# A change to a kernel

A Trainium2 kernel in raw Bass. Each change is traced through the code before it is run; then its result is given, and at the end why.

## The inputs

From the reference program:

~~~python
kernel_name = 'mk_prb_d2_jaxref_r8_6e8930'
~~~

The reference program's inputs, by name, type and shape:

~~~text
L0_attn_x: float32 [4, 512, 128]
L0_attn_wq: float32 [128, 128]
L0_attn_wk: float32 [128, 128]
L0_attn_wv: float32 [128, 128]
L0_attn_wa: float32 [128, 256]
L0_attn_wg: float32 [128, 128]
L0_attn_wo: float32 [128, 128]
L0_attn_rms_scale: float32 [128]
L0_ffn_wqkv: float32 [24, 128]
L0_ffn_w1: float32 [8, 704, 128]
L0_ffn_w2: float32 [8, 128, 352]
L1_attn_A_log: float32 [128, 16]
L1_attn_B_mat: float32 [128, 16]
L1_attn_C_mat: float32 [128, 16]
L1_attn_D_vec: float32 [128]
L1_attn_W_dt: float32 [128, 128]
L1_attn_b_dt: float32 [128]
L1_ffn_router_w: float32 [128, 64]
L1_ffn_router_b: float32 [64]
L1_ffn_w1: float32 [64, 128, 32]
L1_ffn_b1: float32 [64, 32]
L1_ffn_w2: float32 [64, 32, 128]
L1_ffn_b2: float32 [64, 128]
L1_ffn_sw1: float32 [2, 128, 256]
L1_ffn_sb1: float32 [2, 256]
L1_ffn_sw2: float32 [2, 256, 128]
L1_ffn_sb2: float32 [2, 128]
~~~

## The kernel

This version passes the check below. Parts that the changes do not touch are left out, as marked.

~~~python
import math
from contextlib import ExitStack
import concourse.bass as bass
from concourse import mybir
ALU = mybir.AluOpType
ACT = mybir.ActivationFunctionType
AX = mybir.AxisListType.X
F32 = mybir.dt.float32
F32R = mybir.dt.float32r
BF16 = mybir.dt.bfloat16
P = 128
TB = 512
ROUND_TURN = 1.5 * 2.0 ** 10
ROUND_INT = 1.5 * 2.0 ** 23
V_RMS, V_D, V_BDT, V_SB2, V_SB1, V_B1 = 0, 1, 2, 3, 5, 9
N_VEC = 25
class Chain:
    def __init__(self, eng, sem, at=0):
        self.eng, self.sem, self.base, self.n = eng, sem, at, 0
    def __call__(self, ins):
        ins.then_inc(self.sem, 1)
        self.n += 1
        self.wait()
    def wait(self):
        self.eng.wait_ge(self.sem, self.base + self.n)
def program(nc, x, wq, wk, wv, wa, wg, wo, rms_scale, wqkv, w1, w2, A_log, B_mat, C_mat, D_vec, W_dt, b_dt,
            router_w, router_b, rw1, rb1, rw2, rb2, sw1, sb1, sw2, sb2, out):
    NB, T, D = x.shape
    NTOK = NB * T
    NT = NTOK // P
    TPB = TB // P
    E0, F2, _ = w1.shape
    F = F2 // 2
    FT = [(s, min(P, F - s)) for s in range(0, F, P)]
    NF = len(FT)
# ... lines 36 to 39 left out
    ES, _, HS = sw1.shape
# ... lines 41 to 47 left out
    with ExitStack() as ctx:
        def sb(name, shape, dt=F32):
            return ctx.enter_context(nc.sbuf_tensor(name, shape, dt))
        def sem(name):
            return ctx.enter_context(nc.semaphore(name))
        ident = sb("ident", [P, P])
        sel = sb("sel", [P, NG * P], BF16)
        earlier = sb("earlier", [P, E0, E0])
        ones = sb("ones", [P, TB])
        half_pi = sb("half_pi", [P, 1])
# ... lines 58 to 95 left out
        score0 = sb("score0", [P, NT, E0])
        e_raw1 = [sb(f"e_raw1_{j}", [P, 2 * NF, P]) for j in range(2)]
        e_raw2 = [sb(f"e_raw2_{j}", [P, F]) for j in range(2)]
# ... lines 99 to 109 stand in the diff
        win_t = sb("win_t", [P, NTOK])
        cwt = sb("cwt", [P, TB])
        cw_b2 = sb("cw_b2", [E1, 2, TB])
        cw_hm = sb("cw_hm", [P, NTOK], BF16)
        cw_l = sb("cw_l", [P, NTOK], BF16)
        cw_mid = sb("cw_mid", [P, TB], BF16)
        g_raw1 = [sb(f"g_raw1_{j}", [P, GE, H1]) for j in range(2)]
# ... lines 117 to 123 stand in the diff
        g_in = [sem(f"g_in{j}") for j in range(2)]
        g_w2_in = [sem(f"g_w2_in{j}") for j in range(2)]
        dve_own, act_own, pool_own = sem("dve_own"), sem("act_own"), sem("pool_own")
        out_done = sem("out_done")
        consts_ready = sem("consts_ready")
        var_ready, root_ready = sem("var_ready"), sem("root_ready")
        tok_ready = sem("tok_ready")
        small_turned, small_copied = sem("small_turned"), sem("small_copied")
        weights_split = sem("weights_split")
# ... lines 133 to 139 stand in the diff
        u_ready = sem("u_ready")
        dt_made, sp_exp, sp_poly, win_ready = sem("dt_made"), sem("sp_exp"), sem("sp_poly"), sem("win_ready")
        logits_made, r1_arg, r1_exp = sem("logits_made"), sem("r1_arg"), sem("r1_exp")
        cw_ready, cw_turned, cw_copied, cw_split = sem("cw_ready"), sem("cw_turned"), sem("cw_copied"), sem("cw_split")
        sh_made, sh_silu, sh_used, b2_used = sem("sh_made"), sem("sh_silu"), sem("sh_used"), sem("b2_used")
        g_split, h_made, cwx_made = sem("g_split"), sem("h_made"), sem("cwx_made")
        tanh_done, c1_done, hid_done, g_out = sem("tanh_done"), sem("c1_done"), sem("hid_done"), sem("g_out")
        decay_ready, scanned, weighted, y_added = sem("decay_ready"), sem("scanned"), sem("weighted"), sem("y_added")
        y_done, sum_ready, sum_turned, x2_ready = (
            sem("y_done"), sem("sum_ready"), sem("sum_turned"), sem("x2_ready"))
# ... lines 150 to 153 left out
        def blk(buf, b):
            return buf[:, b * TB:(b + 1) * TB]
        act_passed, pool_passed = sem("act_passed"), sem("pool_passed")
        NBLK = NB
# ... lines 158 to 175 stand in the diff
            def load_expert(e, j):
                for half in range(2):
                    r0 = half * F
                    sp.dma_start(e_raw1[j][:, half * NF:half * NF + 2, :],
                                 w1[e, r0:r0 + 2 * P, :].rearrange("... (c p) d -> ... p c d", p=P)
                                 ).then_inc(e_in[j], 16)
                    sp.dma_start(e_raw1[j][0:FT[2][1], half * NF + 2, :],
                                 w1[e, r0 + 2 * P:r0 + F, :]).then_inc(e_in[j], 16)
                sp.dma_start(e_raw2[j][:, :], w2[e, :, :]).then_inc(e_in[j], 16)
# ... lines 185 to 193 left out
            for b in range(NB):
                sp.dma_start(res[:, b * TPB:(b + 1) * TPB, :], x_v[:, b * TPB:(b + 1) * TPB, :]).then_inc(x_in[b], 16)
                if b == 0:
                    sp.dma_start(turn_raw[0:3 * E0, 0, :], wqkv).then_inc(turn_in, 16)
                    sp.dma_start(turn_raw[:, 1, :], W_dt).then_inc(turn_in, 16)
                    sp.dma_start(vec_raw[V_RMS:V_RMS + 1, :], row(rms_scale)).then_inc(turn_in, 16)
                    sp.dma_start(vec_raw[V_D:V_D + 1, :], row(D_vec)).then_inc(turn_in, 16)
                    sp.dma_start(vec_raw[V_BDT:V_BDT + 1, :], row(b_dt)).then_inc(turn_in, 16)
                    sp.dma_start(vec_raw[V_SB2:V_SB2 + ES, :], sb2).then_inc(turn_in, 16)
# ... lines 203 to 207 left out
            for n, w in enumerate((wk, wv, None, None, wg, wq)):
                if w is not None:
                    sp.dma_start(proj_raw[:, n, :], w).then_inc(proj_in, 16)
            sp.dma_start(proj_raw[:, 2:4, :], wa.rearrange("d (c h) -> d c h", h=P)).then_inc(proj_in, 16)
            sp.dma_start(wo_sb[:, :], wo).then_inc(proj_in, 16)
            load_expert(1, 1)
            sp.dma_start(rout_raw[:, :], router_w).then_inc(late_in, 16)
            sp.dma_start(rbias[:, :], row(router_b).to_broadcast([P, E1])).then_inc(late_in, 16)
            sp.dma_start(sw1_raw[:, :, :], sw1.rearrange("e d h -> d e h")).then_inc(late_in, 16)
            sp.dma_start(sw2_sb[:, :, :], sw2.rearrange("e (c h) d -> h (e c) d", h=P)).then_inc(late_in, 16)
            sp.dma_start(b2_sb[:, :], rb2).then_inc(late_in, 16)
            for n, w in enumerate((A_log, B_mat, C_mat)):
                sp.dma_start(ssm_raw[:, n, :], w).then_inc(late_in, 16)
# ... lines 221 to 232 stand in the diff
                    load_group_w1(i * GPI + GPI + j, j)
                for j in range(GPI):
                    sp.wait_ge(g_out, i * GSTEPS + (j + 1) * NBLK + 2)
                    load_group_w2(i * GPI + GPI + j, j)
            for b in range(NB):
                sp.wait_ge(x2_ready, b + 1)
                sp.dma_start(out_v[:, b * TPB:(b + 1) * TPB, :], res[:, b * TPB:(b + 1) * TPB, :]
                             ).then_inc(out_done, 16)
            sp.wait_ge(out_done, 16 * NB)
        @block.gpsimd
        def _(pool):
            own = Chain(pool, pool_own)
            own(pool.memset(ident[:, :], 0.0))
            own(pool.affine_select(out=ident[:, :], in_=ident[:, :], compare_op=ALU.not_equal, fill=1.0,
                                   base=0, pattern=[[-1, P]], channel_multiplier=1))
            pool.nop().then_inc(consts_ready, 1)
            own(pool.memset(earlier[:, :, :], 0.0))
            own(pool.affine_select(out=earlier[:, :, :], in_=earlier[:, :, :], compare_op=ALU.is_ge, fill=1.0,
# ... lines 251 to 256 stand in the diff
                own(pool.tensor_tensor(lo, src, hi.bitcast(F32), ALU.subtract))
            pool.wait_ge(proj_in, 16 * 6)
            split(proj_raw[:, :, :], proj_hi[:, :, :], proj_lo[:, :, :])
            pool.nop().then_inc(weights_split, 1)
            own(pool.memset(sel[:, :], 0.0))
            sel_v = sel[:, :].rearrange("p (c h) -> p c h", h=H1)
            for first in (0, E1):
# ... lines 264 to 269 stand in the diff
            own(pool.tensor_tensor(ssm_cb[:, :], ssm_raw[:, 1, :], ssm_raw[:, 2, :], ALU.mult))
            pool.nop().then_inc(weights_split, 1)
            def split_group(j):
                split(g_raw1[j][:, :, :].rearrange("p e h -> p (e h)"), g_hi[j][:, :], g_lo[j][:, :])
                pool.nop().then_inc(g_split, 1)
# ... lines 275 to 280 stand in the diff
                own(pool.tensor_scalar(p[:, :], e[:, :], -1.0 / 4, 1.0 / 3, ALU.mult, ALU.add))
                own(pool.tensor_tensor(p[:, :], p[:, :], e[:, :], ALU.mult))
                own(pool.tensor_scalar(p[:, :], p[:, :], 1.0, -1.0 / 2, ALU.mult, ALU.add))
                own(pool.tensor_tensor(p[:, :], p[:, :], e[:, :], ALU.mult))
                own(pool.tensor_scalar(p[:, :], p[:, :], 1.0, 1.0, ALU.mult, ALU.add))
                own(pool.tensor_tensor(p[:, :], p[:, :], e[:, :], ALU.mult))
# ... lines 287 to 293 stand in the diff
                    j, tb = divmod(s, NBLK)
                    pool.wait_ge(weighted, i * GSTEPS + s + 1 + RING)
                    pool.nop().then_inc(pool_passed, 1)
                    own(pool.tensor_tensor(blk(y_t, tb), blk(y_t, tb), term_ring[s % 2][:, :], ALU.add))
                    pool.nop().then_inc(y_added, 1)
                    if s % NBLK == NBLK - 1 and not last:
                        pool.wait_ge(g_in[j], i * 16 + 32)
                        pool.wait_ge(h_made, i * GSTEPS + (j + 1) * NBLK)
                        own_split(own, j)
            def own_split(own, j):
                src = g_raw1[j][:, :, :].rearrange("p e h -> p (e h)")
                pool.nop().then_inc(pool_passed, 1)
                own(pool.tensor_scalar(g_hi[j][:, :], src, 1.0, 0.0, ALU.mult, ALU.add))
                own(pool.tensor_tensor(g_lo[j][:, :], src, g_hi[j][:, :].bitcast(F32), ALU.subtract))
                pool.nop().then_inc(g_split, 1)
            pool.nop().then_inc(y_added, 2)
            with pool.Fori(0, NG // GPI - 1) as i:
                turn(i, False)
            turn(NG // GPI - 1, True)
            pool.nop().then_inc(y_done, 1)
        @block.scalar
        def _(act):
            act.wait_ge(var_ready, 1)
            act.activation(nrm[:, 1, :], nrm[:, 0, :], ACT.Sqrt).then_inc(root_ready, 1)
            act.wait_ge(var_ready, 2)
            act.activation(nrm[:, 4, :], nrm[:, 3, :], ACT.Sqrt).then_inc(root_ready, 1)
# ... lines 320 to 343 stand in the diff
                    act.activation(pair[:, :, :], pair[:, :, :], ACT.Exp).then_inc(r0_exp, 1)
                else:
# ... lines 346 to 410 stand in the diff
            for b in range(NBLK):
                e, l, _ = softplus_bufs[b]
                act.wait_ge(dt_made, b + 1)
                own(act.activation(blk(dt_t, b), ps[4 + b][:, :], ACT.Identity, bias=vec_t[:, V_BDT:V_BDT + 1]))
                own(act.activation(e[:, :], blk(dt_t, b), ACT.Abs))
                own(act.activation(e[:, :], e[:, :], ACT.Exp, scale=-1.0))
                own(act.activation(l[:, :], e[:, :], ACT.Ln, bias=1.0))
                act.nop().then_inc(sp_exp, 1)
            for c in range(NSH * NBLK):
                k, tb = divmod(c, NBLK)
# ... lines 421 to 426 left out
                act.activation(hid[:, c % 2, 2, :], ps[2 + c % 2][:, :], ACT.Silu,
                               bias=vec_t[:, V_SB1 + k:V_SB1 + k + 1]).then_inc(sh_silu, 1)
# ... lines 429 to 436 left out
            def decay(i, s):
                act.wait_ge(scanned, i * GSTEPS + s + 1)
                act.nop().then_inc(act_passed, 1)
                act.activation(decay_ring[s % RING][:, :], blk(dt_t, s % NBLK), ACT.Exp,
                               scale=ssm_a[:, bass.ds(i * GPI + s // NBLK, 1)]).then_inc(decay_ready, 1)
            def group_turn(i, last):
                for s in range(GSTEPS):
# ... lines 444 to 447 left out
                    act.activation(sil[:, s % 2, :], ps[s % 2][:, :], ACT.Tanh, scale=0.5,
                                   bias=b1_half[:, bass.ds(g, 1)]).then_inc(tanh_done, 1)
# ... lines 450 to 456 left out
                    act.activation(term_ring[s % 2][:, :], state_ring[s % RING][:, :], ACT.Copy,
                                   scale=ssm_cb[:, bass.ds(g, 1)]).then_inc(weighted, 1)
# ... lines 459 to 465 left out
        def _(dve):
# ... lines 467 to 493 left out
            for t in range(NT):
                dve.tensor_scalar(xr_tok[:, t, :], res[:, t, :], mv[:, t, 0:1], nrm[:, 5, t:t + 1],
                                  ALU.subtract, ALU.mult).then_inc(tok_ready, 1)
# ... lines 497 to 504 left out
            own(dve.tensor_tensor(sb2_sum[:, :], vec_t[:, V_SB2:V_SB2 + 1], vec_t[:, V_SB2 + 1:V_SB2 + 2], ALU.add))
            dve.nop().then_inc(small_copied, 1)
            for b in range(NBLK):
                dve.wait_ge(hi_ready, b + 1)
                dve.tensor_tensor(blk(xn_lo, b), ps[b][:, :], blk(xn_hi, b).bitcast(F32), ALU.subtract
                                  ).then_inc(lo_ready, 1)
            dve.wait_ge(qkv_made, 1)
            own(dve.tensor_copy(qkv[:, :, :].rearrange("p t c -> p (t c)"), ps[0][:, 0:NT * 3 * E0]))
            dve.nop().then_inc(qkv_copied, 1)
            for b in range(NBLK):
# ... lines 515 to 527 stand in the diff
                return a[:, :, None, :].to_broadcast([P, NT, E0, E0])
            pr = pair[:, :, :].rearrange("p t (e j) -> p t e j", j=E0)
            pr2 = pair2[:, :, :].rearrange("p t (e j) -> p t e j", j=E0)
# ... lines 531 to 534 left out
            own(dve.tensor_tensor(pr, pr, over_e(den), ALU.subtract))
            dve.nop().then_inc(r0_arg, 1)
# ... lines 537 to 544 left out
            dve.wait_ge(consts_ready, 2)
# ... lines 546 to 550 left out
            own(dve.tensor_tensor(ex, lg, rrow[:, 0, :, None].to_broadcast([P, NT, E0]), ALU.subtract))
            dve.nop().then_inc(r0_arg, 1)
            dve.wait_ge(r0_exp, 2)
            own(dve.tensor_tensor(ex, ex, rank, ALU.mult))
            own(dve.tensor_reduce(rrow[:, 1, :], ex, AX, ALU.add))
            own(dve.reciprocal(rrow[:, 2, :], rrow[:, 1, :]))
            own(dve.tensor_tensor(score0[:, :, :], ex, rrow[:, 2, :, None].to_broadcast([P, NT, E0]), ALU.mult))
            dve.nop().then_inc(gated, 2)
            dve.nop().then_inc(o_added, 2)
# ... lines 560 to 624 stand in the diff
                        r = res[:, bass.ds(i * TPB, TPB), :].rearrange("p t d -> p (t d)")
                        att(dve.tensor_tensor(r, r, ps[6][:, :], ALU.add))
                def add_output(o):
                    j, tb = divmod(o, NBLK)
                    dve.wait_ge(o_made, i * OUTS + o + 3)
                    dve.wait_ge(o_added, i * OUTS + o + 1)
                    for n in range(TPB):
                        t = tb * TPB + n
                        ins = dve.scalar_tensor_tensor(
                            res[:, t, :], ps[4 + o % 2][:, n * P:(n + 1) * P],
                            score0[:, t, bass.ds(i * EPI + j, 1)], res[:, t, :], ALU.mult, ALU.add)
                    ins.then_inc(o_added, 1)
                for s in range(STEPS):
                    tb, ft = divmod(s % (NBLK * NF), NF)
                    M = FT[ft][1]
                    dve.wait_ge(g_made, i * STEPS + s + 1)
                    dve.wait_ge(silu_done, i * STEPS + s + 3)
                    dve.wait_ge(o_made, i * OUTS + s // NF + 1)
                    dve.tensor_tensor(hid[0:M, tb % 2, ft, :], sil[0:M, s % 2, :], ps[2 + s % 2][0:M, :],
                                      ALU.mult).then_inc(gated, 1)
# ... lines 645 to 654 stand in the diff
            own.wait()
            norm_stats(1)
            dve.wait_ge(root_ready, 3)
            own(dve.reciprocal(nrm[:, 2, :], nrm[:, 1, :]))
            for t in range(NT):
                dve.tensor_scalar(xn_tok[:, t, :], res[:, t, :], mv[:, t, 0:1], nrm[:, 2, t:t + 1],
                                  ALU.subtract, ALU.mult).then_inc(tok_ready, 1)
            for b in range(NBLK):
                dve.wait_ge(u_ready, b + 1)
                own(dve.tensor_copy(blk(xn_hi, b), blk(u_t, b)))
                dve.nop().then_inc(hi_ready, 1)
# ... lines 666 to 750 left out
            for b in range(NBLK):
                dve.wait_ge(sum_turned, b + 1)
                r = res[:, b * TPB:(b + 1) * TPB, :].rearrange("p t d -> p (t d)")
                dve.tensor_tensor(r, r, ps[b][:, :], ALU.add).then_inc(x2_ready, 1)
        @block.tensor
        def _(pe):
            pe.wait_ge(consts_ready, 1)
# ... lines 758 to 760 left out
            pe.transpose(ps[7][:, 2 * P:3 * P], turn_raw[:, 1, :], ident[:, :]).then_inc(small_turned, 1)
            def turn_tiles(src, bank, first):
                for t in range(NT):
                    pe.wait_ge(tok_ready, first + t + 1)
                    ins = pe.transpose(ps[bank + t // TPB][:, (t % TPB) * P:(t % TPB + 1) * P], src[:, t, :], ident[:, :])
                    if t % TPB == TPB - 1:
                        ins.then_inc(turned, 1)
# ... lines 768 to 772 left out
            for t in range(NT):
                ins = product(pe, ps[0][:, t * 3 * E0:(t + 1) * 3 * E0],
# ... lines 775 to 806 stand in the diff
                pe.wait_ge(gated, i * STEPS + s + 1)
                product(pe, ps[2 + s % 2][0:m, :], e_hi[j][:, F + f0:F + f0 + m], e_lo[j][:, F + f0:F + f0 + m],
# ... lines 809 to 814 stand in the diff
                    for ft, (f0, m) in enumerate(FT):
                        ins = pe.matmul(ps[4 + o % 2][:, n * P:(n + 1) * P],
# ... lines 817 to 823 stand in the diff
                def act_step(n):
# ... lines 825 to 867 stand in the diff
                    ins.then_inc(att_pe, 1)
            pe.wait_ge(weights_split, 1)
            pe.wait_ge(qkv_copied, 1)
            pe.nop().then_inc(o_made, 2)
            AHEAD = 2
            for s in range(AHEAD):
# ... lines 874 to 880 stand in the diff
                        hidden(i + 1, s + AHEAD - STEPS)
                    if s % NF == NF - 1:
                        output(i, s // NF)
            with pe.Fori(0, NB - 1) as i:
                turn(i, False)
            turn(NB - 1, True)
# ... lines 887 to 894 left out
            for t in range(NT):
                ins = product(pe, ps[t // 8][:, (t % 8) * E1:(t % 8 + 1) * E1],
                              xn_hi[:, t * P:(t + 1) * P], xn_lo[:, t * P:(t + 1) * P], rout_hi[:, :], rout_lo[:, :])
                if t % 8 == 7:
                    ins.then_inc(logits_made, 1)
            def shared_in(c):
                k, tb = divmod(c, NBLK)
# ... lines 902 to 906 left out
            def shared_out(c):
                k, tb = divmod(c, NBLK)
# ... lines 909 to 919 left out
            for b in range(NBLK):
# ... lines 921 to 923 left out
                for n in range(TPB):
                    ins = pe.transpose(ps[b % 2][:, n * P:(n + 1) * P], xn_tok[:, b * TPB + n, :], ident[:, :])
# ... lines 926 to 931 left out
            def expert_in(i, s):
                j, tb = divmod(s, NBLK)
# ... lines 934 to 942 left out
            def expert_out(i, s, last):
                j, tb = divmod(s, NBLK)
# ... lines 945 to 962 left out
            for b in range(NBLK):
                pe.wait_ge(sum_ready, b + 1)
                for n in range(TPB):
                    ins = pe.transpose(ps[b][:, n * P:(n + 1) * P], y_t[:, b * TB + n * P:b * TB + (n + 1) * P],
# ... lines 967 to 989 left out
~~~

## The check

Each version is built for the chip and then run in the instruction-level simulator with its race detector on. The run must end, and the outputs must be finite and agree with the reference within bounds. A version can fail by a data race, a semaphore race, a deadlock, NaN or inf, wrong values, a read of memory that it has not written, or a refusal by the build. The simulator fills memory that was never written with NaN and refuses most reads of bytes that still belong to an earlier tile. The race detector takes semaphore waits and drains, with what follows from them, as order. Queue order serves between TensorE's matmuls and transposes, except in the row-tile case below; on another engine it does not order a compute instruction's write after an earlier compute instruction's read, whatever the distance. It also counts as data races, when nothing orders them, two engines on one PSUM bank and 32-partition quadrant, reads included; two matmuls from different row tiles of one tiling mode into one bank and quadrant; and two Pool instructions in which different Q7 cores both read or both write the same 16 partitions, the cores being counted from each operand's start partition. A wait on an engine's compute instruction covers its earlier compute instructions. Most reads of SBUF or PSUM bytes last written under another tensor's name are refused, padding included.

## Change 1, to the kernel above

~~~diff
--- before.py
+++ after.py
@@ -99,11 +99,12 @@
         e_hi = [sb(f"e_hi_{j}", [P, F2], F32R) for j in range(2)]
         e_lo = [sb(f"e_lo_{j}", [P, F2], F32R) for j in range(2)]
         e_w2 = [sb(f"e_w2_{j}", [P, NF, P]) for j in range(2)]
+        e_t = [sb(f"e_t_{j}", [P, F2]) for j in range(2)]
+        e_w2_t = [sb(f"e_w2_t_{j}", [P, NF, P]) for j in range(2)]
         sil = sb("sil", [P, 2, TB])
         hid = sb("hid", [P, 2, NF, TB])
         at = {n: sb(f"at_{n}", [P, TB]) for n in (
-            "k", "kv", "ar", "ai", "sq", "m2", "mag", "decay", "theta", "neg", "coarse", "fine",
-            "cos", "sin", "zr", "zi")}
+            "k", "kv", "ar", "ai", "sq", "m2", "mag", "decay", "theta", "neg", "q", "s0", "s1")}
         u_t = xr_tok[:].rearrange("p a b -> p (a b)")
         y_t = xn_tok[:].rearrange("p a b -> p (a b)")
         dt_t = sb("dt_t", [P, NTOK])
@@ -117,7 +118,8 @@
         g_hi = [sb(f"g_hi_{j}", [P, P], F32R) for j in range(2)]
         g_lo = [sb(f"g_lo_{j}", [P, P], F32R) for j in range(2)]
         g_w2 = [sb(f"g_w2_{j}", [P, P]) for j in range(2)]
-        ps = [ctx.enter_context(nc.psum_tensor(f"ps{i}", [P, TB], F32)) for i in range(8)]
+        psum = ctx.enter_context(nc.psum_tensor("psum", [P, 8, TB], F32))
+        ps = [psum[:, n, :] for n in range(8)]
         x_in = [sem(f"x_in{b}") for b in range(NB)]
         turn_in, proj_in, late_in = sem("turn_in"), sem("proj_in"), sem("late_in")
         e_in = [sem(f"e_in{j}") for j in range(2)]
@@ -133,7 +135,7 @@
         turned, hi_ready, lo_ready = sem("turned"), sem("hi_ready"), sem("lo_ready")
         qkv_made, qkv_copied = sem("qkv_made"), sem("qkv_copied")
         r0_arg, r0_exp = sem("r0_arg"), sem("r0_exp")
-        e_turned, e_hi_ready, e_lo_ready = sem("e_turned"), sem("e_hi_ready"), sem("e_lo_ready")
+        e_turned, e_copied, e_split, w2_ready = sem("e_turned"), sem("e_copied"), sem("e_split"), sem("w2_ready")
         a_made, g_made, silu_done, gated = sem("a_made"), sem("g_made"), sem("silu_done"), sem("gated")
         o_made, o_added = sem("o_made"), sem("o_added")
         att_pe, att_act, att_dve = sem("att_pe"), sem("att_act"), sem("att_dve")
@@ -158,18 +160,18 @@
         EPI = 2
         STEPS = EPI * NBLK * NF
         OUTS = EPI * NBLK
-        N_ATT_PE, N_ATT_ACT, N_ATT_DVE = 7, 14, 29
-        PREP_HI, PREP_LO = 4, 2
+        N_ATT_PE, N_ATT_ACT, N_ATT_DVE = 7, 15, 29
         GPI = 2
         GSTEPS = GPI * NBLK
         hid_ring = [hid[:, r, 0, :] for r in range(2)]
         c1_ring = [hid[:, r, 1, :] for r in range(2)]
         RING = 4
         decay_ring = [at[n] for n in ("k", "kv", "m2", "mag")]
-        state_ring = [at[n] for n in ("ar", "ai", "zr", "zi")]
-        term_ring = [at[n] for n in ("sq", "coarse")]
+        state_ring = [at[n] for n in ("ar", "ai", "decay", "theta")]
+        term_ring = [at[n] for n in ("sq", "neg")]
         softplus_bufs = [[at[n] for n in names] for names in (
-            ("cos", "zr", "sin"), ("m2", "decay", "mag"), ("k", "kv", "ar"), ("ai", "coarse", "fine"))]
+            ("s0", "s1", "q"), ("m2", "decay", "mag"), ("k", "kv", "ar"), ("ai", "neg", "sq"))]
+        A = {n: a[:, :] for n, a in at.items()}
         block = ctx.enter_context(nc.Block())
         @block.sync
         def _(sp):
@@ -221,12 +223,9 @@
             load_group(0, 0)
             load_group(1, 1)
             with sp.Fori(0, NB - 1) as i:
-                sp.wait_ge(e_turned, i * 6 + 3)
-                load_expert(i * 2 + 2, 0)
-                sp.wait_ge(e_turned, i * 6 + 6)
-                load_expert(i * 2 + 3, 1)
-            sp.wait_ge(e_turned, (NB - 1) * 6 + 3)
-            load_expert(0, 0)
+                for j in range(EPI):
+                    sp.wait_ge(e_turned, i * 2 * EPI + 2 * j + 2)
+                    load_expert(i * EPI + EPI + j, j)
             with sp.Fori(0, NG // GPI - 1) as i:
                 for j in range(GPI):
                     sp.wait_ge(g_split, i * GPI + j + 1)
@@ -251,6 +250,8 @@
                                    base=0, pattern=[[-1, E0], [1, E0]], channel_multiplier=0))
             own(pool.memset(ones[:, :], 1.0))
             own(pool.memset(half_pi[:, :], math.pi / 2))
+            for j in range(EPI):
+                own(pool.memset(e_w2_t[j][:, :, :], 0.0))
             pool.nop().then_inc(consts_ready, 1)
             def split(src, hi, lo):
                 own(pool.tensor_scalar(hi, src, 1.0, 0.0, ALU.mult, ALU.add))
@@ -264,6 +265,16 @@
                 own(pool.affine_select(out=sel_v, in_=sel_v, compare_op=ALU.not_equal, fill=1.0,
                                        base=-first, pattern=[[-1, E1], [0, H1]], channel_multiplier=1))
             own(pool.memset(cw_l[:, :], 0.0))
+            def expert_w1(j):
+                split(e_t[j][:, :], e_hi[j][:, :], e_lo[j][:, :])
+                pool.nop().then_inc(e_split, 1)
+            def expert_w2(j):
+                own(pool.tensor_scalar(e_w2[j][:, :, :], e_w2_t[j][:, :, :], 1.0, 0.0, ALU.mult, ALU.add))
+                pool.nop().then_inc(w2_ready, 1)
+            for j in range(EPI):
+                pool.wait_ge(e_copied, 2 * j + 2)
+                expert_w1(j)
+                expert_w2(j)
             pool.wait_ge(late_in, 16 * 8)
             split(rout_raw[:, :], rout_hi[:, :], rout_lo[:, :])
             split(sw1_raw[:, :, :], sw1_hi[:, :, :], sw1_lo[:, :, :])
@@ -275,6 +286,19 @@
             for j in range(GPI):
                 pool.wait_ge(g_in[j], 16)
                 split_group(j)
+            n0 = own.n
+            with pool.Fori(0, NB - 1) as i:
+                own = Chain(pool, pool_own, i * 3 * EPI + n0)
+                for j in range(EPI):
+                    pool.wait_ge(e_copied, i * 2 * EPI + 2 * EPI + 2 * j + 1)
+                    pool.wait_ge(g_made, i * STEPS + (j + 1) * NBLK * NF)
+                    pool.nop().then_inc(pool_passed, 1)
+                    expert_w1(j)
+                    pool.wait_ge(e_copied, i * 2 * EPI + 2 * EPI + 2 * j + 2)
+                    pool.wait_ge(o_made, i * OUTS + (j + 1) * NBLK + 2)
+                    pool.nop().then_inc(pool_passed, 1)
+                    expert_w2(j)
+            own = Chain(pool, pool_own, n0 + (NB - 1) * 3 * EPI)
             for b in range(NBLK):
                 pool.wait_ge(sp_exp, b + 1)
                 e, _, p = softplus_bufs[b]
@@ -287,7 +311,7 @@
                 pool.nop().then_inc(sp_poly, 1)
             pool.wait_ge(cw_turned, NBLK)
             own(pool.tensor_scalar(y_t, u_t, vec_t[:, V_D:V_D + 1], 0.0, ALU.mult, ALU.add))
-            n0 = own.n
+            n0 = own.base + own.n
             def turn(i, last):
                 own = Chain(pool, pool_own, i * (GSTEPS + 2 * GPI) + n0)
                 for s in range(GSTEPS):
@@ -320,24 +344,25 @@
             for b in range(NBLK):
                 act.wait_ge(turned, b + 1)
                 act.activation(blk(xn_hi, b), ps[b][:, :], ACT.Copy).then_inc(hi_ready, 1)
-            def prep_w1(j, base):
-                n = base * 3
-                act.wait_ge(e_turned, n + 1)
-                act.activation(e_hi[j][:, 0:F], ps[6][:, 0:F], ACT.Copy).then_inc(e_hi_ready, 1)
-                act.wait_ge(e_turned, n + 2)
-                act.activation(e_hi[j][:, F:F2], ps[7][:, 0:F], ACT.Copy).then_inc(e_hi_ready, 1)
-            def prep_w2(j, base):
-                act.wait_ge(e_turned, base * 3 + 3)
-                act.activation(e_w2[j][:, 0:2, :], ps[6][:, 0:2 * P].rearrange("p (c d) -> p c d", d=P),
-                               ACT.Copy).then_inc(e_hi_ready, 1)
-                act.activation(e_w2[j][0:FT[2][1], 2, :], ps[6][0:FT[2][1], 2 * P:3 * P],
-                               ACT.Copy).then_inc(e_hi_ready, 1)
+            def copy_w1(j, before):
+                act.wait_ge(e_turned, before + 1)
+                own(act.activation(e_t[j][:, :].rearrange("p (n f) -> p n f", f=F), psum[:, 6:8, 0:F], ACT.Copy))
+                act.nop().then_inc(e_copied, 1)
+            def copy_w2(j, before, bank):
+                act.wait_ge(e_turned, before + 2)
+                own(act.activation(e_w2_t[j][:, 0:2, :], ps[bank][:, 0:2 * P].rearrange("p (c d) -> p c d", d=P),
+                                   ACT.Copy))
+                own(act.activation(e_w2_t[j][0:FT[2][1], 2, :], ps[bank][0:FT[2][1], 2 * P:3 * P], ACT.Copy))
+                act.nop().then_inc(e_copied, 1)
             for b in range(NBLK):
                 act.wait_ge(turned, NBLK + b + 1)
                 act.activation(blk(xr_hi, b), ps[4 + b][:, :], ACT.Identity,
                                scale=vec_t[:, V_RMS:V_RMS + 1]).then_inc(hi_ready, 1)
-            prep_w1(0, 0)
-            prep_w2(0, 0)
+            own = Chain(act, act_own)
+            act.wait_ge(consts_ready, 2)
+            for j in range(EPI):
+                copy_w1(j, 2 * j)
+                copy_w2(j, 2 * j, 6 + j)
             for n in range(2):
                 act.wait_ge(r0_arg, n + 1)
                 if n == 0:
@@ -346,65 +371,78 @@
                     act.activation(rsm[:, 1, :, :], rsm[:, 1, :, :], ACT.Exp).then_inc(r0_exp, 1)
             act.nop().then_inc(silu_done, 2)
             act.nop().then_inc(att_act, 1)
-            act.wait_ge(consts_ready, 2)
-            with act.Fori(0, NB) as i:
-                own = Chain(act, att_act, i * N_ATT_ACT + 1)
+            n0 = own.n
+            def turn(i, last):
+                nonlocal own
+                att = Chain(act, att_act, i * N_ATT_ACT + 1)
+                own = Chain(act, act_own, i * 3 * EPI + n0)
                 def pe_step(n):
                     act.wait_ge(att_pe, i * N_ATT_PE + n)
                 def dve_step(n):
                     act.wait_ge(att_dve, i * N_ATT_DVE + 1 + n)
+                def attention(s):
+                    if s == 2:
+                        pe_step(2)
+                        att(act.activation(A["k"], ps[6][:, :], ACT.Copy))
+                    if s == 5:
+                        pe_step(3)
+                        att(act.activation(A["ar"], ps[6][:, :], ACT.Copy))
+                        att(act.activation(A["sq"], A["ar"], ACT.Square))
+                    if s == 6:
+                        pe_step(4)
+                        att(act.activation(A["ai"], ps[7][:, :], ACT.Copy))
+                        att(act.activation(A["m2"], A["ai"], ACT.Square))
+                        att(act.activation(A["neg"], A["ar"], ACT.Abs))
+                    if s == 8:
+                        pe_step(5)
+                        dve_step(3)
+                        att(act.activation(A["sq"], ps[6][:, :], ACT.Silu))
+                        att(act.activation(A["mag"], A["m2"], ACT.Sqrt))
+                    if s == 9:
+                        pe_step(6)
+                        att(act.activation(A["q"], ps[7][:, :], ACT.Copy))
+                    if s == 11:
+                        dve_step(6)
+                        att(act.activation(A["decay"], A["mag"], ACT.Sigmoid))
+                        att(act.activation(A["theta"], A["k"], ACT.Arctan))
+                    if s == 16:
+                        dve_step(18)
+                        att(act.activation(A["m2"], A["theta"], ACT.Abs))
+                        att(act.activation(A["mag"], A["theta"], ACT.Sin, scale=math.pi))
+                        att(act.activation(A["k"], A["m2"], ACT.Sin, scale=-math.pi, bias=half_pi[:, 0:1]))
+                        att(act.activation(A["theta"], A["mag"], ACT.Square))
                 for s in range(STEPS):
-                    if s == 6:
-                        act.wait_ge(o_made, i * OUTS + 2)
-                        prep_w1(1, i * 2 + 1)
-                    if s == 8:
-                        prep_w2(1, i * 2 + 1)
-                    if s == 14:
-                        act.wait_ge(o_made, i * OUTS + NBLK + 2)
-                        prep_w1(0, i * 2 + 2)
-                    if s == 16:
-                        prep_w2(0, i * 2 + 2)
-                    if s == 0:
-                        pe_step(1)
-                        own(act.activation(at["k"][:, :], ps[6][:, :], ACT.Copy))
-                    if s == 2:
-                        pe_step(3)
-                        own(act.activation(at["ar"][:, :], ps[6][:, :], ACT.Copy))
-                    if s == 3:
-                        pe_step(4)
-                        own(act.activation(at["ai"][:, :], ps[7][:, :], ACT.Copy))
-                        own(act.activation(at["sq"][:, :], at["ar"][:, :], ACT.Square))
-                        own(act.activation(at["m2"][:, :], at["ai"][:, :], ACT.Square))
-                        own(act.activation(at["neg"][:, :], at["ar"][:, :], ACT.Abs))
-                    if s == 6:
-                        dve_step(3)
-                        own(act.activation(at["mag"][:, :], at["m2"][:, :], ACT.Sqrt))
-                    if s == 8:
-                        own(act.activation(at["decay"][:, :], at["mag"][:, :], ACT.Sigmoid))
-                        dve_step(6)
-                        own(act.activation(at["theta"][:, :], at["k"][:, :], ACT.Arctan))
-                    if s == 14:
-                        dve_step(17)
-                        own(act.activation(at["m2"][:, :], at["theta"][:, :], ACT.Abs))
-                        own(act.activation(at["mag"][:, :], at["theta"][:, :], ACT.Sin, scale=math.pi))
-                        own(act.activation(at["k"][:, :], at["m2"][:, :], ACT.Sin, scale=-math.pi,
-                                           bias=half_pi[:, 0:1]))
-                        own(act.activation(at["sq"][:, :], at["mag"][:, :], ACT.Square))
-                    if s == 18:
-                        pe_step(5)
-                        own(act.activation(at["m2"][:, :], ps[6][:, :], ACT.Silu))
                     M = FT[s % NF][1]
                     act.wait_ge(a_made, i * STEPS + s + 1)
                     act.wait_ge(gated, i * STEPS + s + 1)
                     act.activation(sil[0:M, s % 2, :], ps[s % 2][0:M, :], ACT.Silu).then_inc(silu_done, 1)
-                assert own.n == N_ATT_ACT
+                    attention(s)
+                    if last:
+                        continue
+                    copied = (i + 1) * 2 * EPI
+                    if s == 12:
+                        act.wait_ge(e_split, i * EPI + 1)
+                        copy_w1(0, copied)
+                    if s == 15:
+                        act.wait_ge(w2_ready, i * EPI + 1)
+                        copy_w2(0, copied, 6)
+                    if s == 18:
+                        act.wait_ge(e_split, i * EPI + 2)
+                        copy_w1(1, copied + 2)
+                    if s == 21:
+                        act.wait_ge(w2_ready, i * EPI + 2)
+                        copy_w2(1, copied + 2, 7)
+                assert att.n == N_ATT_ACT
+            with act.Fori(0, NB - 1) as i:
+                turn(i, False)
+            turn(NB - 1, True)
+            own = Chain(act, act_own, n0 + (NB - 1) * 3 * EPI)
             act.wait_ge(late_in, 16 * 8)
             act.wait_ge(var_ready, 3)
             act.activation(nrm[:, 1, :], nrm[:, 0, :], ACT.Sqrt).then_inc(root_ready, 1)
             for b in range(NBLK):
                 act.wait_ge(turned, 2 * NBLK + b + 1)
                 act.activation(blk(u_t, b), ps[b][:, :], ACT.Copy).then_inc(u_ready, 1)
-            own = Chain(act, act_own)
             own(act.activation(ssm_a[:, :], ssm_raw[:, 0, :], ACT.Exp))
             own(act.activation(ssm_a[:, :], ssm_a[:, :], ACT.Copy, scale=-1.0))
             own(act.activation(b1_half[:, :], vec_t[:, V_B1:V_B1 + NG], ACT.Copy, scale=0.5))
@@ -515,13 +553,6 @@
                 dve.wait_ge(hi_ready, NBLK + b + 1)
                 dve.scalar_tensor_tensor(blk(xr_lo, b), ps[4 + b][:, :], vec_t[:, V_RMS:V_RMS + 1],
                                          blk(xr_hi, b).bitcast(F32), ALU.mult, ALU.subtract).then_inc(lo_ready, 1)
-            def prep(base, j):
-                for half in range(2):
-                    dve.wait_ge(e_hi_ready, base * PREP_HI + half + 1)
-                    dve.tensor_tensor(e_lo[j][:, half * F:(half + 1) * F], ps[6 + half][:, 0:F],
-                                      e_hi[j][:, half * F:(half + 1) * F].bitcast(F32), ALU.subtract
-                                      ).then_inc(e_lo_ready, 1)
-            prep(0, 0)
             def over_e(a):
                 return a[:, :, :, None].to_broadcast([P, NT, E0, E0])
             def over_j(a):
@@ -560,65 +591,59 @@
             dve.nop().then_inc(att_dve, 1)
             with dve.Fori(0, NB) as i:
                 att = Chain(dve, att_dve, i * N_ATT_DVE + 1)
-                A = {n: a[:, :] for n, a in at.items()}
                 def pe_step(n):
                     dve.wait_ge(att_pe, i * N_ATT_PE + n)
                 def act_step(n):
                     dve.wait_ge(att_act, i * N_ATT_ACT + 1 + n)
                 def attention(s):
-                    if s == 1:
-                        pe_step(2)
+                    if s == 2:
+                        pe_step(1)
                         act_step(1)
                         att(dve.tensor_tensor(A["kv"], ps[7][:, :], A["k"], ALU.mult))
-                    if s == 4:
+                    if s == 6:
                         act_step(5)
                         att(dve.tensor_tensor(A["m2"], A["m2"], A["sq"], ALU.add))
                         att(dve.tensor_scalar(A["m2"], A["m2"], 2.0 ** -110, 2.0 ** 117, ALU.max, ALU.min))
-                    if s == 6:
-                        act_step(7)
+                    if s == 9:
+                        act_step(8)
                         att(dve.tensor_tensor(A["k"], A["neg"], A["mag"], ALU.add))
                         att(dve.reciprocal(A["m2"], A["k"]))
-                    if s == 7:
                         att(dve.tensor_tensor(A["k"], A["ai"], A["m2"], ALU.mult))
+                    if s == 10:
                         att(dve.tensor_scalar(A["neg"], A["ar"], 0.0, -2.0, ALU.is_lt, ALU.mult))
-                    if s == 8:
+                        att(dve.tensor_scalar(A["m2"], A["neg"], 1.0, 1.0 / math.pi, ALU.add, ALU.mult))
+                    if s == 11:
                         act_step(9)
-                        att(dve.scalar_tensor_tensor(A["theta"], A["neg"], 1.0, A["theta"], ALU.add, ALU.mult))
-                    if s == 9:
-                        att(dve.scalar_tensor_tensor(A["theta"], A["neg"], -math.pi / 4, A["theta"],
-                                                     ALU.mult, ALU.add))
-                        att(dve.tensor_scalar(A["theta"], A["theta"], 1.0 / math.pi, None, ALU.mult))
-                    if s == 10:
-                        att(dve.tensor_scalar(A["coarse"], A["theta"], ROUND_TURN, ROUND_TURN, ALU.add, ALU.subtract))
-                        att(dve.tensor_tensor(A["fine"], A["theta"], A["coarse"], ALU.subtract))
-                    if s == 11:
-                        att(dve.tensor_tensor_scan(A["zr"], ones[:, :], A["coarse"], 0.0, ALU.mult, ALU.add))
+                        att(dve.tensor_tensor(A["q"], A["q"], A["sq"], ALU.mult))
                     if s == 12:
-                        att(dve.tensor_tensor_scan(A["zi"], ones[:, :], A["fine"], 0.0, ALU.mult, ALU.add))
-                        att(dve.tensor_scalar(A["coarse"], A["zr"], ROUND_INT, ROUND_INT, ALU.add, ALU.subtract))
+                        act_step(11)
+                        att(dve.tensor_tensor(A["theta"], A["theta"], A["m2"], ALU.mult))
+                        att(dve.scalar_tensor_tensor(A["theta"], A["neg"], -0.25, A["theta"], ALU.mult, ALU.add))
+                        att(dve.tensor_scalar(A["ar"], A["theta"], ROUND_TURN, ROUND_TURN, ALU.add, ALU.subtract))
                     if s == 13:
-                        att(dve.tensor_tensor(A["zr"], A["zr"], A["coarse"], ALU.subtract))
-                        att(dve.tensor_tensor(A["theta"], A["zr"], A["zi"], ALU.add))
-                    if s == 15:
-                        act_step(13)
-                        att(dve.scalar_tensor_tensor(A["sin"], A["mag"], 2.0, A["k"], ALU.mult, ALU.mult))
-                        att(dve.tensor_scalar(A["cos"], A["sq"], -2.0, 1.0, ALU.mult, ALU.add))
+                        att(dve.tensor_tensor(A["ai"], A["theta"], A["ar"], ALU.subtract))
+                        att(dve.tensor_tensor_scan(A["k"], ones[:, :], A["ar"], 0.0, ALU.mult, ALU.add))
+                        att(dve.tensor_tensor_scan(A["theta"], ones[:, :], A["ai"], 0.0, ALU.mult, ALU.add))
+                    if s == 14:
+                        att(dve.tensor_scalar(A["ar"], A["k"], ROUND_INT, ROUND_INT, ALU.add, ALU.subtract))
+                        att(dve.tensor_tensor(A["k"], A["k"], A["ar"], ALU.subtract))
+                        att(dve.tensor_tensor(A["theta"], A["k"], A["theta"], ALU.add))
                     if s == 16:
-                        att(dve.tensor_tensor(A["zr"], A["kv"], A["cos"], ALU.mult))
-                        att(dve.tensor_tensor(A["zi"], A["kv"], A["sin"], ALU.mult))
+                        act_step(15)
+                        att(dve.scalar_tensor_tensor(A["neg"], A["mag"], 2.0, A["k"], ALU.mult, ALU.mult))
+                        att(dve.tensor_scalar(A["m2"], A["theta"], -2.0, 1.0, ALU.mult, ALU.add))
                     if s == 17:
-                        att(dve.tensor_tensor_scan(A["coarse"], A["decay"], A["zr"], 0.0, ALU.mult, ALU.add))
-                        att(dve.tensor_tensor_scan(A["fine"], A["decay"], A["zi"], 0.0, ALU.mult, ALU.add))
+                        att(dve.tensor_tensor(A["k"], A["kv"], A["m2"], ALU.mult))
+                        att(dve.tensor_tensor(A["mag"], A["kv"], A["neg"], ALU.mult))
                     if s == 18:
-                        att(dve.tensor_tensor(A["coarse"], A["coarse"], A["cos"], ALU.mult))
-                        att(dve.tensor_tensor(A["fine"], A["fine"], A["sin"], ALU.mult))
+                        att(dve.tensor_tensor_scan(A["ar"], A["decay"], A["k"], 0.0, ALU.mult, ALU.add))
+                        att(dve.tensor_tensor_scan(A["ai"], A["decay"], A["mag"], 0.0, ALU.mult, ALU.add))
                     if s == 19:
-                        att(dve.tensor_tensor(A["coarse"], A["coarse"], A["fine"], ALU.add))
+                        att(dve.tensor_tensor(A["ar"], A["ar"], A["m2"], ALU.mult))
+                        att(dve.tensor_tensor(A["ai"], A["ai"], A["neg"], ALU.mult))
+                        att(dve.tensor_tensor(A["ar"], A["ar"], A["ai"], ALU.add))
                     if s == 20:
-                        pe_step(6)
-                        act_step(14)
-                        att(dve.tensor_tensor(A["coarse"], ps[7][:, :], A["coarse"], ALU.mult))
-                        att(dve.tensor_tensor(A["kv"], A["coarse"], A["m2"], ALU.mult))
+                        att(dve.tensor_tensor(A["kv"], A["ar"], A["q"], ALU.mult))
                     if s == 23:
                         pe_step(7)
                         dve.wait_ge(o_added, i * OUTS + OUTS + 1)
@@ -645,10 +670,6 @@
                     if s % NF == 2 and s >= 5:
                         add_output((s - 5) // NF)
                     attention(s)
-                    if s == 6:
-                        prep(i * 2 + 1, 1)
-                    if s == 14:
-                        prep(i * 2 + 2, 0)
                 add_output(OUTS - 1)
                 assert att.n == N_ATT_DVE
             dve.wait_ge(o_added, NB * OUTS + 2)
@@ -775,32 +796,31 @@
                               xn_hi[:, t * P:(t + 1) * P], xn_lo[:, t * P:(t + 1) * P],
                               turn_hi[:, 0, 0:3 * E0], turn_lo[:, 0, 0:3 * E0])
             ins.then_inc(qkv_made, 1)
-            def turn_expert(j, part, base):
-                if part < 2:
-                    if part == 0:
-                        pe.wait_ge(e_in[j], turn_expert.loads)
+            def turn_w1(j, loads):
+                pe.wait_ge(e_in[j], loads)
+                for half in range(2):
                     for n, (f0, m) in enumerate(FT):
-                        ins = pe.transpose(ps[6 + part][:, f0:f0 + m], e_raw1[j][0:m, part * NF + n, :],
+                        ins = pe.transpose(ps[6 + half][:, f0:f0 + m], e_raw1[j][0:m, half * NF + n, :],
                                            ident[0:m, 0:m])
-                    ins.then_inc(e_turned, 1)
-                else:
-                    pe.wait_ge(e_hi_ready, base * PREP_HI + 1)
-                    pe.wait_ge(e_lo_ready, base * PREP_LO + 1)
-                    for n, (f0, m) in enumerate(FT):
-                        ins = pe.transpose(ps[6][0:m, n * P:(n + 1) * P], e_raw2[j][:, f0:f0 + m], ident[:, :])
-                    ins.then_inc(e_turned, 1)
+                ins.then_inc(e_turned, 1)
+            def turn_w2(j, before, bank):
+                pe.wait_ge(e_copied, before + 1)
+                for n, (f0, m) in enumerate(FT):
+                    ins = pe.transpose(ps[bank][0:m, n * P:(n + 1) * P], e_raw2[j][:, f0:f0 + m], ident[:, :])
+                ins.then_inc(e_turned, 1)
             pe.wait_ge(hi_ready, 2 * NBLK)
             pe.wait_ge(lo_ready, 2 * NBLK)
-            turn_expert.loads = 80
-            for part in range(3):
-                turn_expert(0, part, 0)
+            for j in range(EPI):
+                if j > 0:
+                    pe.wait_ge(e_copied, 2 * j)
+                turn_w1(j, 80)
+                turn_w2(j, 2 * j, 6 + j)
             def hidden(i, s):
                 j, r = divmod(s, NBLK * NF)
                 tb, ft = divmod(r, NF)
                 f0, m = FT[ft]
                 if r == 0:
-                    pe.wait_ge(e_hi_ready, (i * EPI + j) * PREP_HI + PREP_HI)
-                    pe.wait_ge(e_lo_ready, (i * EPI + j) * PREP_LO + PREP_LO)
+                    pe.wait_ge(e_split, i * EPI + j + 1)
                 pe.wait_ge(silu_done, i * STEPS + s + 1)
                 product(pe, ps[s % 2][0:m, :], e_hi[j][:, f0:f0 + m], e_lo[j][:, f0:f0 + m],
                         blk(xn_hi, tb), blk(xn_lo, tb)).then_inc(a_made, 1)
@@ -809,6 +829,8 @@
                         blk(xn_hi, tb), blk(xn_lo, tb)).then_inc(g_made, 1)
             def output(i, o):
                 j, tb = divmod(o, NBLK)
+                if tb == 0:
+                    pe.wait_ge(w2_ready, i * EPI + j + 1)
                 pe.wait_ge(gated, i * STEPS + o * NF + NF + 2)
                 pe.wait_ge(o_added, i * OUTS + o + 1)
                 for n in range(TPB):
@@ -817,7 +839,7 @@
                                         hid[0:m, tb % 2, ft, n * P:(n + 1) * P], e_w2[j][0:m, ft, :],
                                         start=(ft == 0), stop=(ft == NF - 1))
                 ins.then_inc(o_made, 1)
-            def attention(i, s):
+            def attention(i, s, last):
                 def project(n, bank):
                     product(pe, ps[bank][:, :], proj_hi[:, n, :], proj_lo[:, n, :],
                             xr_hi[:, bass.ds(i * TB, TB)], xr_lo[:, bass.ds(i * TB, TB)]).then_inc(att_pe, 1)
@@ -825,43 +847,42 @@
                     pe.wait_ge(att_act, i * N_ATT_ACT + 1 + n)
                 def dve_step(n):
                     pe.wait_ge(att_dve, i * N_ATT_DVE + 1 + n)
+                copied = (i + 1) * 2 * EPI
                 if s == 0:
+                    act_step(0)
+                    pe.wait_ge(e_copied, copied)
+                    project(1, 7)
+                if s == 1:
                     dve_step(0)
-                    pe.wait_ge(e_hi_ready, i * 2 * PREP_HI + PREP_HI)
-                    pe.wait_ge(e_lo_ready, i * 2 * PREP_LO + PREP_LO)
                     project(0, 6)
-                if s == 1:
-                    project(1, 7)
-                if s == 2:
+                if s == 3:
                     act_step(1)
                     project(2, 6)
-                if s == 3:
+                if s == 4:
                     dve_step(1)
                     project(3, 7)
-                if s == 5:
-                    act_step(3)
-                    turn_expert.loads = i * 80 + 80
-                    turn_expert(1, 0, i * 2 + 1)
-                    turn_expert(1, 1, i * 2 + 1)
+                if s == 6:
+                    act_step(2)
+                    project(4, 6)
                 if s == 7:
-                    turn_expert(1, 2, i * 2 + 1)
-                if s == 13:
-                    pe.wait_ge(e_hi_ready, i * 2 * PREP_HI + 2 * PREP_HI)
-                    pe.wait_ge(e_lo_ready, i * 2 * PREP_LO + 2 * PREP_LO)
-                    turn_expert.loads = i * 80 + 160
-                    turn_expert(0, 0, i * 2 + 2)
-                    turn_expert(0, 1, i * 2 + 2)
-                if s == 15:
-                    turn_expert(0, 2, i * 2 + 2)
-                if s == 18:
-                    pe.wait_ge(e_hi_ready, i * 2 * PREP_HI + 3 * PREP_HI)
-                    pe.wait_ge(e_lo_ready, i * 2 * PREP_LO + 3 * PREP_LO)
-                    project(4, 6)
-                if s == 19:
+                    act_step(4)
                     project(5, 7)
+                if not last:
+                    if s == 10:
+                        act_step(9)
+                        turn_w1(0, i * 80 + 160)
+                    if s == 13:
+                        turn_w2(0, copied, 6)
+                    if s == 16:
+                        pe.wait_ge(e_copied, copied + 2)
+                        turn_w1(1, i * 80 + 160)
+                    if s == 19:
+                        turn_w2(1, copied + 2, 7)
                 if s == 22:
-                    act_step(14)
+                    act_step(7)
                     dve_step(28)
+                    if not last:
+                        pe.wait_ge(e_copied, copied + 3)
                     for n in range(TPB):
                         ins = pe.matmul(ps[6][:, n * P:(n + 1) * P], at["kv"][:, n * P:(n + 1) * P], wo_sb[:, :],
                                         start=True, stop=True)
@@ -874,7 +895,7 @@
                 hidden(0, s)
             def turn(i, last):
                 for s in range(STEPS):
-                    attention(i, s)
+                    attention(i, s, last)
                     if s + AHEAD < STEPS:
                         hidden(i, s + AHEAD)
                     elif not last:
~~~

### Trace

1. The hunks, in order.
 - Buffers: adds `e_t` and `e_w2_t` (two slots each); `at` loses coarse, fine, cos, sin, zr, zi and gains q, s0, s1.
 - PSUM: one `psum` tensor, with `ps[n]` as its views.
 - Semaphores: e_hi_ready and e_lo_ready give way to e_copied, e_split, w2_ready.
 - Constants: N_ATT_ACT becomes 15; rings and softplus buffers are renamed.
 - SP: loads wait on e_turned at 4 per turn; the final dummy load is gone.
 - Pool: memsets `e_w2_t`, splits the first two experts, and gets a Fori for the others.
 - ACT: copy_w1/copy_w2 on banks 6 and 7; attention is rescheduled and the last turn peeled.
 - DVE: prep removed, attention rescheduled.
 - PE: turn_w1/turn_w2, new waits, projections moved.

2. Sizes. The four softplus sets are indexed by NBLK = NB, so NB = 4. The three-way FT gives NF = 3, STEPS = 24, OUTS = 8. SBUF gains 16F + 3072 bytes per partition and loses 6144, at most 3072 net. The total cannot be formed, because many allocations are left out.

3. Chain counts. ACT adds 1 (s2), 2 (s5), 3 (s6), 2 (s8), 1 (s9), 2 (s11), 4 (s16), which is 15. DVE adds 1, 2, 3, 2, 1, 3, 3, 3, 2, 2, 2, 3, 1 and 1 at s23, which is 29. PE increments att_pe at s0, 1, 3, 4, 6, 7, 22, which is 7. All match the constants.
 `act_own` takes 1 + 2 per expert, so 6 per turn. The base `i * 3 * EPI + n0` with n0 = 6 continues exactly, and after the loop it is n0 + 18. Pool takes 2 + 1 per expert, also 6. The later `n0 = own.base + own.n` carries the total forward. `nonlocal own` rebinds the cell that copy_w1 uses.

4. Start-up. Could the first experts wait in a circle? PE passes hi_ready and lo_ready at 8, so the xr reads of banks 4 to 7 are over. It writes banks 6 and 7 and sets e_turned = 1. ACT has `consts_ready` 2, which Pool raises before any proj wait. It copies and sets e_copied = 1; PE's turn_w2 waits for 1 and uses bank 6; ACT reaches 2. PE waits `e_copied, 2 * j` = 2, turns expert 1, waits 3, and uses bank 7; ACT reaches 4. The load of expert 1 needs no wait on e_turned. Pool waits 2 and 4 and splits both experts before late_in. No circle.

5. New operands. copy_w1 reads `psum[:, 6:8, 0:F]` with ScalarE, two banks in one instruction; the Trainium skill states that one instruction may read several PSUM banks on trn2. The output is the matching [P, 2, F] view of `e_t`. Pool reads only SBUF (`e_t`, `e_w2_t`), so its ban on PSUM is kept.
 Does Pool read unwritten bytes in w2's short third chunk? `pool.memset(e_w2_t[j]...)` fills all of it before consts_ready reaches 2, and ACT waits for 2 before its partial write. `e_t` is filled in all F2 columns on 128 partitions.

6. Banks 6 and 7 in a middle turn.
 - s0: project(1,7) waits e_copied ≥ 4(i+1), so the last w2 copy from bank 7 is over.
 - s1: project(0,6) waits dve_step(0), hence the previous turn's residual read of bank 6.
 - s3: act_step(1) frees bank 6 (k). s4: dve_step(1) frees bank 7 (kv).
 - s6: act_step(2) is the ar copy from 6. s7: act_step(4) is the ai copy from 7; the order is k, ar, sq, ai.
 - s10: act_step(9) covers Silu from 6 (seventh) and the q copy from 7 (ninth).
 - s13 waits copied+1, s16 copied+2, s19 copied+3.
 - s22: act_step(7) and copied+3 free bank 6, while ACT may still be reading bank 7. These are different banks, so no collision.
 In the last turn nothing uses bank 6 between Silu and s22.

7. Expert buffer reuse, turn 0. Pool waits e_copied ≥ 5 and g_made ≥ 12 before rewriting `e_hi[0]`; 12 is the last hidden product of expert 0. `e_w2[0]` waits o_made ≥ 6, the seed 2 plus four outputs. Expert 1 waits 24 and 10.
 ACT overwrites `e_t[0]` at s12 after e_split ≥ 1, and `e_w2_t[0]` at s15 after w2_ready ≥ 1. In turn 1 these become 3 and 3, and for slot 1, 4 and 4. PE hidden(1,0) waits e_split ≥ 3, hidden(1,12) waits 4, output(1,4) waits w2_ready ≥ 4. Each is the right generation.
 SP reloads slot j after e_turned ≥ 4i + 2j + 2, when both raw matrices are turned. e_in is awaited at 80, then 160 + 80i. Six reloads, experts 2 to 7, serve three non-last turns.

8. Can the steady state deadlock? PE s13 needs ACT s12, which needs a_made 13 (hidden(12), issued at PE s10), gated 13 (DVE s10) and e_turned 5 (PE s10). DVE s9 needs ACT s8; ACT s8 needs DVE s6; DVE s6 needs the fifth ACT step at s6, and ACT s6 needs only gated 7 from DVE s4.
 DVE s16 needs ACT s16, which needs DVE's 18 steps through s14. ACT s15 before it needs PE s13. PE s22 needs DVE s20, which needs ACT s20; ACT s18 needs PE s16.
 PE s22 also asks hidden(i+1,0) for e_split: Pool needs ACT s12 and g_made 12, both past. Pool's last wait, o_made 10, comes from PE s23, and turn 1 asks for that w2 only at output 4. Every edge goes backward.

9. Attention buffers. Does ACT overwrite a live value? sq is rewritten at s8 after dve_step(3), past DVE's use. m2 is written by DVE in s9 and s10 after act_step(8), past Sqrt. ar in s12 follows act_step(11), past Abs; k in s13 follows Arctan by the same wait. At s16, dve_step(18) covers the reads of k and theta.
 m2, mag, k and theta then stay with DVE. q and decay survive to s20 and s18. Across turns, ACT's s2 write of k follows project(0), whose dve_step(0) covers all 29 DVE steps. kv is rewritten only after DVE itself waited pe_step(7).

10. Arithmetic. m2 = (neg+1)/π, theta·m2 − 0.25·neg equals the former expression divided by π. Splitting coarse and fine, the scans, and subtracting the rounded value are the same. cos = 1 − 2 sin², sin = 2 sin·cos, and the last product is (projection 5 × Silu of projection 4) × scan, regrouped only. The values agree to rounding.

11. Later rings. The twelve softplus names are distinct, as are the ten ring names. sq and neg now serve softplus and then `term_ring`; ACT writes them after `scanned`, behind the DVE window work. The reader lines of the softplus buffers are left out, so this order is not fully shown. Pool's softplus now follows its expert loop, whose waits all come from turns that do not need softplus.

12. Weighing. No fault is found. The riskiest new access is Pool's rewrite of `e_hi[0]` while PE runs ahead; `pool.wait_ge(g_made, i * STEPS + (j + 1) * NBLK * NF)` closes it. The unseen residue is the SBUF total and the softplus readers. The forecast is a pass.

Verdict before the run: it passes the check (chance of passing: 82 in 100).

### Result

The version passed the check.

## Why change 1 passed

A near version failed with a data race:

~~~text
PsumBankConflict: PSUM bank conflict (core 0): PE WRITE(psum) and the earlier Activation READ(psum) both use PSUM bank 7, partitions 0-31, and nothing orders them: the earlier instruction is Activation instruction #37 and engine PE is only synchronized with Activation instructions through #36.
Prior Instruction I-748 : ACT Activation wait:S[att_pe]>=R[Activation_tmp_745] out=[dt.float32@at_q_set:[[512, 128], [1, 512]]] in=[dt.float32@psum_set+3584:[[4096, 128], [1, 512]], 0, 1, 0] func=ActivationFunctionType.Copy  update:S[att_act]++1
[cut]
~~~

From that version to this one:

~~~diff
--- before.py
+++ after.py
@@ -606,5 +606,5 @@
                         att(dve.tensor_scalar(A["m2"], A["m2"], 2.0 ** -110, 2.0 ** 117, ALU.max, ALU.min))
                     if s == 9:
-                        act_step(9)
+                        act_step(8)
                         att(dve.tensor_tensor(A["k"], A["neg"], A["mag"], ALU.add))
                         att(dve.reciprocal(A["m2"], A["k"]))
@@ -614,5 +614,5 @@
                         att(dve.tensor_scalar(A["m2"], A["neg"], 1.0, 1.0 / math.pi, ALU.add, ALU.mult))
                     if s == 11:
-                        act_step(8)
+                        act_step(9)
                         att(dve.tensor_tensor(A["q"], A["q"], A["sq"], ALU.mult))
                     if s == 12:
@@ -870,5 +870,5 @@
                 if not last:
                     if s == 10:
-                        act_step(8)
+                        act_step(9)
                         turn_w1(0, i * 80 + 160)
                     if s == 13:
@@ -880,5 +880,5 @@
                         turn_w2(1, copied + 2, 7)
                 if s == 22:
-                    act_step(8)
+                    act_step(7)
                     dve_step(28)
                     if not last:
~~~

The tightest place is PE's bank reuse at s == 10 of a non-last turn: `turn_w1(0, i * 80 + 160)` transposes into banks 6 and 7. ACT reads bank 6 for Silu and then bank 7 for `A["q"]`. Counting ACT's chain gives k 1, ar 2, sq 3, ai 4, m2 5, neg 6, Silu 7, Sqrt 8, q copy 9. `act_step(9)` therefore waits for the last read of either bank.

The near version had `act_step(8)` at that place, which covers the chain only through Sqrt. The message names the ACT Copy into `at_q_set` from `psum_set+3584`, which is bank 7, against a PE write of that bank, with PE synchronized through #36 and the copy being #37. The PE instruction is not printed; it is likely a transpose of the second half in `turn_w1`. Nothing else helped: the last `silu_done` wait before it, in `hidden(i, 11)`, reaches only the Silu of s == 9, which ACT issues just before the copy.

The deciding rule is in the check and the PSUM skill page: two engines on one bank and quadrant must be ordered, reads included.

On a chip. No chip run of this version is shown, and a pass in the simulator leaves that open.

The trace in hindsight. The forecast was right. Step 6 decided it: "act_step(9) covers Silu from 6 (seventh) and the q copy from 7 (ninth)" is exactly the order that the near version lacked.

Step 8 is false where it says "ACT s6 needs only gated 7 from DVE s4". ACT also waits there for a_made 7 and, in `attention`, for `pe_step(4)`, which PE raises with project(3, 7) at s4. These come from earlier work, so no cycle follows.

Step 2 infers NB = 4 from the softplus list, and its SBUF total rests on left-out lines. Step 11 rests on left-out lines for the softplus readers. The pass settles the SBUF total and the softplus order for the simulator; it does not prove NB = 4. Step 12 ranks the `e_hi[0]` rewrite as riskiest; the near run shows the bank 7 reuse as a place that did break.

To carry over. When a rescheduled kernel lets TensorE reuse several PSUM banks behind one semaphore wait, count the reader engine's increments in order and check that the wait reaches the last read of every bank written, not just the first.
